# A change to a kernel

A Trainium2 kernel in raw Bass. Each change is traced through the code before it is run; then its result is given, and at the end why.

## The inputs

From the reference program:

~~~python
kernel_name = 'mk_cond_resid_d4_seqx_r2_4bebe5'
~~~

The reference program's inputs, by name, type and shape:

~~~text
x: float32 [32, 128, 2048]
cond_128: float32 [32, 128]
fside_S_0: float32 [128]
L0_cond_W0: float32 [128, 128]
L0_cond_b0: float32 [128]
L0_cond_W1: float32 [128, 128]
L0_cond_b1: float32 [128]
L0_cond_W2: float32 [128, 8]
L0_cond_b2: float32 [8]
L0_cond_weight: float32 [8, 128, 128, 1]
L0_cond_bias_k: float32 [8, 128]
L1_cond_weight: float32 [128, 32, 9]
L1_cond_c_weight: float32 [128, 128]
L2_cond_W0: float32 [128, 128]
L2_cond_b0: float32 [128]
L2_cond_W1: float32 [128, 128]
L2_cond_b1: float32 [128]
L2_cond_W2: float32 [128, 8]
L2_cond_b2: float32 [8]
L2_cond_weight: float32 [8, 128, 128, 1]
L2_cond_bias_k: float32 [8, 128]
L3_cond_W0: float32 [128, 128]
L3_cond_b0: float32 [128]
L3_cond_W1: float32 [128, 128]
L3_cond_b1: float32 [128]
L3_cond_W2: float32 [128, 8]
L3_cond_b2: float32 [8]
L3_cond_weight: float32 [8, 128, 128, 1]
L3_cond_bias_k: float32 [8, 128]
~~~

## The kernel

This version passes the check below.

~~~python
import itertools
from contextlib import ExitStack
import concourse.bass as bass
from concourse import mybir
F32 = mybir.dt.float32
F32R = mybir.dt.float32r
ALU = mybir.AluOpType
ACT = mybir.ActivationFunctionType
AX_X = mybir.AxisListType.X
P = 128
B = 32
L = 2048
K = 8
PH = 4
G = 4
CG = P // G
T = L // PH
TAPS = 9
SHIFTS = 3
TAPMATS = SHIFTS * PH
NL = 3
OG = 16
NOG = P // OG
HO = OG // G
LANES = 4
MIXES = NL * NOG
BY_SCALAR = [t % 2 == 0 or t in (9, 21) for t in range(MIXES)]
DIAGONAL = OG * (LANES - 1) + HO
DMA = 16
PAIR = 2
QUAD = 4
HALVES = 2
PER = PH // HALVES
YBUFS = 4
CONV_A = 18
LAG = 2
LAST_WAIT = 5
N_COND, N_B0, N_B1, N_W0 = 0, B, B + NL, B + 2 * NL
N_W1 = N_W0 + NL * P
N_W2 = N_W1 + NL * P
N_B2 = N_W2 + NL * K
N_ONES = N_B2 + K
NB = NL * B
NET_COLS = N_ONES + NB
def rows(g):
    return slice(CG * g, CG * (g + 1))
def wait(eng, semaphore, value):
    if value > 0:
        eng.wait_ge(semaphore, value)
def cond_resid_kernel(nc, x, net, consts, mix, bias, conv, c_weight, w3, out):
    with ExitStack() as ctx:
        def sb(name, shape, dt=F32):
            return ctx.enter_context(nc.sbuf_tensor(name, shape, dt))
        def sem(name):
            return ctx.enter_context(nc.semaphore(name))
        def two(name, shape, dt=F32):
            return [sb(f"{name}{j}", shape, dt) for j in range(2)]
        x_sb = two("x_sb", [P, G, T])
        x_hi = two("x_hi", [P, PER, T], F32R)
        x_lo = two("x_lo", [P, PER, T], F32R)
        x1_hi = two("x1_hi", [P, PH, T + 2], F32R)
        x1_lo = two("x1_lo", [P, PH, T + 2], F32R)
        x2_hi = two("x2_hi", [P, G, T], F32R)
        x2_lo = two("x2_lo", [P, G, T], F32R)
        y_all = sb("y_all", [P, YBUFS, PER, T])
        a0_hi = two("a0_hi", [P, G, P], F32R)
        a0_lo = two("a0_lo", [P, G, P], F32R)
        m_hi = two("m_hi", [P, G, P], F32R)
        m_lo = two("m_lo", [P, G, P], F32R)
        a0_rep = sb("a0_rep", [P, 2, G, PAIR, P])
        m_rep = sb("m_rep", [P, 2, G, PAIR, P])
        a0_all = sb("a0_all", [P, B, P])
        m_all = sb("m_all", [P, B, P])
        conv_hi = sb("conv_hi", [P, TAPMATS, P], F32R)
        conv_lo = sb("conv_lo", [P, TAPMATS, P], F32R)
        c0_all = sb("c0_all", [P, B])
        d_all = sb("d_all", [P, G, B])
        e_all = sb("e_all", [P, B])
        consts_sb = sb("consts_sb", [P, P + DIAGONAL + HO + 1 + CG])
        eye_sb, diagonal_sb = consts_sb[:, 0:P], consts_sb[:, P:P + DIAGONAL]
        mask_sb = consts_sb[:, P + DIAGONAL:P + DIAGONAL + HO]
        fside_sb = consts_sb[:, P + DIAGONAL + HO:P + DIAGONAL + HO + 1]
        eye32_sb = consts_sb[:, P + DIAGONAL + HO + 1:]
        a0_dram = nc.dram_tensor("a0_pairs", [B // PAIR, P, PAIR * P], F32).ap()
        d_dram = nc.dram_tensor("d_rows", [P, B], F32).ap()
        m_dram = nc.dram_tensor("m_pairs", [B // PAIR, P, PAIR * P], F32).ap()
        conv_f = sb("conv_f", [P, TAPMATS, P])
        cw_sb = sb("cw_sb", [P, P])
        d_sb = sb("d_sb", [P, B])
        bias_sb = sb("bias_sb", [K, NL, P])
        att3_diag = sb("att3_diag", [K, K, B])
        ones_k = sb("ones_k", [K, P])
        idle_sb = sb("idle_sb", [P, 2 * P], F32R)
        hid0 = sb("hid0", [P, NL, B])
        hid1 = sb("hid1", [P, NL, B])
        lmax = sb("lmax", [NB, 1])
        lsub = sb("lsub", [NB, K])
        lexp = sb("lexp", [NB, K])
        lsum = sb("lsum", [NB, 1])
        linv = sb("linv", [NB, 1])
        shares = sb("shares", [NB, LANES, K, HO])
        spread = sb("spread", [P, NL, B, HO])
        att_t = sb("att_t", [K, NL, B])
        c2_sb = sb("c2_sb", [P, B])
        c2_att = sb("c2_att", [P, K, B])
        m_flat = m_all[:].rearrange("p n m -> p (n m)")
        mix_f, mix_diagonal = [], []
        for flat in (m_flat[:, 0:2 * NOG * P], m_flat[:, 2 * NOG * P:], a0_rep[:].rearrange("p s g k m -> p (s g k m)")):
            at = flat.shape[1] - NOG * P
            mix_f.append(flat[:, at:].rearrange("p (g m) -> p g m", g=NOG))
            mix_diagonal.append([flat[:, first - skip:first - skip + G * (P + HO)].rearrange(
                "p (j m) -> p j m", j=G)[:, :, skip:skip + DIAGONAL]
                for first, skip in ((at, 0), (at + G * P + LANES * OG, P + HO - DIAGONAL))])
        rep_flat = m_rep[:].rearrange("p s g k m -> p (s g k m)")
        net_sb = rep_flat[:, 0:NET_COLS]
        w3_sb = rep_flat[:, K * P:2 * K * P].rearrange("p (k m) -> p k m", k=K)
        def x_parts(n, h):
            if n == 1:
                return x2_hi[1][:, PER * h:PER * (h + 1)], x2_lo[1][:, PER * h:PER * (h + 1)]
            return x_hi[h][:], x_lo[h][:]
        a23_all = [y_all[:].rearrange("p s q t -> p (s q t)").rearrange("p (n m) -> p n m", n=B), m_all]
        cond_sb = net_sb[:, N_COND:N_COND + B]
        w0_sb = net_sb[:, N_W0:N_W0 + NL * P].rearrange("p (n m) -> p n m", n=NL)
        w1_sb = net_sb[:, N_W1:N_W1 + NL * P].rearrange("p (n m) -> p n m", n=NL)
        w2_sb = net_sb[:, N_W2:N_W2 + NL * K].rearrange("p (n k) -> p n k", n=NL)
        b2_sb, ones_sb = net_sb[0:NL, N_B2:N_B2 + K], net_sb[0:NL, N_ONES:N_ONES + NB]
        b0_sb, b1_sb = net_sb[:, N_B0:N_B0 + NL], net_sb[:, N_B1:N_B1 + NL]
        def banks(name, n):
            return ctx.enter_context(nc.psum_tensor(name, [P, n, T], F32))
        cv_ps = banks("cv_ps", G)
        aux_ps = banks("aux_ps", G)
        net_loaded = sem("net_loaded")
        net2_loaded = sem("net2_loaded")
        consts_loaded = sem("consts_loaded")
        mix_loaded = [sem(f"mix_loaded{n}") for n in range(NL)]
        bias_loaded = sem("bias_loaded")
        c_weight_loaded = sem("c_weight_loaded")
        d_ready = sem("d_ready")
        d_saved = sem("d_saved")
        d_loaded = sem("d_loaded")
        conv_loaded = sem("conv_loaded")
        e_loaded = sem("e_loaded")
        x_loaded = [sem(f"x_loaded{j}") for j in range(2)]
        x_first = [sem(f"x_first{j}") for j in range(2)]
        a0_rep_loaded = [sem(f"a0_rep_loaded{j}") for j in range(2)]
        m_rep_loaded = [sem(f"m_rep_loaded{j}") for j in range(2)]
        stored = [sem(f"stored{j}") for j in range(YBUFS)]
        a0_saved = [sem(f"a0_saved{j}") for j in range(2)]
        m_saved = [sem(f"m_saved{j}") for j in range(2)]
        chain = sem("chain")
        pool_chain = sem("pool_chain")
        h_made = [sem(f"h{n}_made") for n in range(2)]
        gelus = [sem(f"gelus{n}") for n in range(2)]
        logits_made = sem("logits_made")
        logits_less_max = sem("logits_less_max")
        exp_done = sem("exp_done")
        shares_ready = sem("shares_ready")
        att_made = sem("att_made")
        ones_set = sem("ones_set")
        idle_set = sem("idle_set")
        att3_diag_ready = sem("att3_diag_ready")
        att_t_made = sem("att_t_made")
        att_t_ready = sem("att_t_ready")
        spread_ready = sem("spread_ready")
        mix_made = sem("mix_made")
        mix_eyed = [sem(f"mix_eyed{n}") for n in range(NL)]
        mix_out_v = sem("mix_out_v")
        mix_out_a = sem("mix_out_a")
        c_made = sem("c_made")
        bias_out = sem("bias_out")
        c2_att_ready = sem("c2_att_ready")
        e_made = sem("e_made")
        e_out = sem("e_out")
        m_made = sem("m_made")
        m_out = sem("m_out")
        zero_cols = sem("zero_cols")
        conv_split = sem("conv_split")
        a0_split = sem("a0_split")
        m_split = sem("m_split")
        x_hi_done = sem("x_hi_done")
        x_lo_done = sem("x_lo_done")
        l0_done = sem("l0_done")
        x1_hi_done = sem("x1_hi_done")
        x1_lo_done = sem("x1_lo_done")
        conv_done = sem("conv_done")
        x2_hi_done = sem("x2_hi_done")
        x2_lo_done = sem("x2_lo_done")
        y_done = sem("y_done")
        y_out = sem("y_out")
        last_out = sem("last_out")
        prep_ps = [cv_ps[:, 2, :], cv_ps[:, 3, :], cv_ps[:, 0, :], cv_ps[:, 1, :]]
        RING = len(prep_ps)
        mix_ps = [*prep_ps, aux_ps[:, 2, :], aux_ps[:, 3, :], aux_ps[:, 0, :]]
        MIX_RING = len(mix_ps)
        def mix_bank(t):
            return mix_ps[t % MIX_RING].rearrange("p (j b o) -> p b j o", j=G, b=B)
        def mix_columns(t):
            layer, u = t // NOG, t % NOG
            to = a0_all if layer == 0 else a23_all[layer - 1]
            return to[:, :, OG * u:OG * (u + 1)].rearrange("p b (j o) -> p b j o", j=G)
        def mix_taken(t):
            return mix_out_a if BY_SCALAR[t] else mix_out_v, sum(by == BY_SCALAR[t] for by in BY_SCALAR[:t + 1])
        h_ps = [[cv_ps[:, h, 0:B]] + [aux_ps[:, 2 * h + n, 0:B] for n in range(NL - 1)] for h in range(2)]
        logits_ps = cv_ps[:, 2, 0:K]
        att_ps = aux_ps[:, 0, 0:NB].rearrange("p (n b) -> p n b", b=B)
        att_t_ps = aux_ps[0:K, 1, 0:NB].rearrange("k (n b) -> k n b", b=B)
        c0_ps, d_ps, c2_ps, e_ps = (aux_ps[:, 1, P + B * i:P + B * (i + 1)] for i in range(4))
        att3_ps = aux_ps[:, 1, 2 * P:2 * P + K * B].rearrange("p (k n) -> p k n", k=K)
        block = ctx.enter_context(nc.Block())
        @block.sync
        def _(sp):
            def load_half(n, h):
                sp.dma_start(x_sb[n % 2][:, PER * h:PER * (h + 1)],
                             x[n, :, PER * h:PER * (h + 1), :]).then_inc(x_first[h], DMA)
            def load(n):
                wait(sp, x_lo_done, HALVES * (n - 1))
                sp.dma_start(x_sb[n % 2][:], x[n]).then_inc(x_loaded[n % 2], DMA)
            def save(src, scratch, first, last, saved):
                sp.dma_start(scratch[first:last].rearrange("q p x -> p q x"),
                             src[:, PAIR * first:PAIR * last, :].rearrange("p (q n) m -> p q (n m)",
                                                                           n=PAIR)).then_inc(saved, DMA)
            def replicate(scratch, dst, loaded, pair, phases):
                for p in phases:
                    sp.dma_start(dst[rows(p), pair % 2].rearrange("c g n m -> c g (n m)"),
                                 scratch[pair].rearrange("(g c) x -> c g x", g=G)).then_inc(loaded[pair % 2], DMA)
            def replicate_a0(pair, phases):
                if pair < B // PAIR:
                    sp.wait_ge(a0_saved[min(pair, 1)], DMA)
                    wait(sp, a0_split, 2 * PAIR * (pair - 1))
                    replicate(a0_dram, a0_rep, a0_rep_loaded, pair, phases)
            def replicate_m(pair, phases):
                if pair < B // PAIR:
                    sp.wait_ge(m_saved[min(PAIR * pair // QUAD, 1)], DMA)
                    wait(sp, m_split, 2 * PAIR * (pair - 1))
                    replicate(m_dram, m_rep, m_rep_loaded, pair, phases)
            def store_last(p):
                k = HALVES * (B - 1) + p // PER
                if p % 2 == 0:
                    sp.wait_ge(y_out, PH * (B - 1) + p // 2 + 1)
                else:
                    sp.wait_ge(last_out, p // 2 + 1)
                sp.dma_start(out[B - 1, :, p, :], y_all[:, k % YBUFS, p % PER]).then_inc(stored[k % YBUFS], DMA)
            def store(n, h):
                k = HALVES * n + h
                sp.wait_ge(y_out, PH * n + PER * (h + 1))
                sp.dma_start(out[n, :, PER * h:PER * (h + 1), :], y_all[:, k % YBUFS]).then_inc(stored[k % YBUFS], DMA)
            sp.dma_start(net_sb[:, :N_W1], net[:, :N_W1]).then_inc(net_loaded, DMA)
            sp.dma_start(net_sb[:, N_W1:], net[:, N_W1:]).then_inc(net2_loaded, DMA)
            sp.dma_start(mix_f[0], mix[:, 0]).then_inc(mix_loaded[0], DMA)
            sp.dma_start(consts_sb[:], consts).then_inc(consts_loaded, DMA)
            sp.dma_start(cw_sb[:], c_weight).then_inc(c_weight_loaded, DMA)
            for n in range(1, NL):
                sp.dma_start(mix_f[n], mix[:, n]).then_inc(mix_loaded[n], DMA)
            sp.dma_start(bias_sb[:], bias.rearrange("k (n m) -> k n m", n=NL)).then_inc(bias_loaded, DMA)
            load_half(0, 0)
            load_half(0, 1)
            sp.dma_start(w3_sb, w3.rearrange("p (k m) -> p k m", k=K)).then_inc(e_loaded, DMA)
            sp.dma_start(conv_f[:], conv).then_inc(conv_loaded, DMA)
            sp.wait_ge(d_ready, 1)
            sp.dma_start(d_dram, d_sb[:]).then_inc(d_saved, DMA)
            sp.wait_ge(*mix_taken(NOG - 2))
            sp.wait_ge(*mix_taken(NOG - 1))
            save(a0_all, a0_dram, 0, 1, a0_saved[0])
            replicate_a0(0, range(PH))
            load(1)
            save(a0_all, a0_dram, 1, B // PAIR, a0_saved[1])
            load(2)
            sp.wait_ge(d_saved, DMA)
            for p in range(PH):
                sp.dma_start(d_all[rows(p)], d_dram.rearrange("(g c) b -> c g b", g=G)).then_inc(d_loaded, DMA)
            sp.wait_ge(mix_made, MIXES)
            replicate_a0(1, range(PH))
            sp.wait_ge(m_out, 1)
            save(m_all, m_dram, 0, QUAD // PAIR, m_saved[0])
            sp.wait_ge(e_made, 1)
            sp.wait_ge(bias_out, 1)
            replicate_m(0, range(PH))
            load(3)
            sp.wait_ge(m_out, B // QUAD)
            save(m_all, m_dram, QUAD // PAIR, B // PAIR, m_saved[1])
            for n in range(B):
                part = range(PER * (n % 2), PER * (n % 2 + 1))
                replicate_a0(n // 2 + 2, part)
                replicate_m(n // 2 + 1, part)
                if n + 4 < B:
                    load(n + 4)
                if 0 <= n - 1 < B - 1:
                    store(n - 1, 0)
                    store(n - 1, 1)
            for p in range(PH):
                store_last(p)
            for j in range(YBUFS):
                parts = HALVES * B // YBUFS + (j in [(HALVES * (B - 1) + h) % YBUFS for h in range(HALVES)])
                sp.wait_ge(stored[j], DMA * parts)
        @block.tensor
        def _(pe):
            def hidden(layer, n):
                pe.wait_ge(net2_loaded if layer else net_loaded, DMA)
                if layer:
                    pe.wait_ge(gelus[0], n + 1)
                w, a = (w1_sb[:, n, :], hid0[:, n, :]) if layer else (w0_sb[:, n, :], cond_sb)
                pe.matmul(h_ps[layer][n], w, a, start=True, stop=True).then_inc(h_made[layer], 1)
            def logits():
                pe.matmul(logits_ps[0:NB], ones_sb, b2_sb, start=True, stop=False, skip_group_check=True)
                for n in range(NL):
                    pe.wait_ge(gelus[1], n + 1)
                    mm = pe.matmul(logits_ps[rows(n)], hid1[:, n, :], w2_sb[:, n, :], start=False, stop=True,
                                   skip_group_check=True)
                mm.then_inc(logits_made, 1)
            def attention():
                pe.wait_ge(consts_loaded, DMA)
                pe.wait_ge(shares_ready, 1)
                pe.matmul(att_ps.rearrange("p n b -> p (n b)"), shares[:].rearrange("q c k o -> q (c k o)"),
                          eye_sb[0:NB, 0:NB], start=True, stop=True).then_inc(att_made, 1)
                bias_d()
                pe.matmul(att_t_ps.rearrange("k n b -> k (n b)"), shares[:, 0, :, 0], eye_sb[0:NB, 0:NB], start=True,
                          stop=True).then_inc(att_t_made, 1)
            def fill(n):
                for _ in range(n):
                    pe.matmul(prep_ps[1][:, 0:2 * P], idle_sb[:, 0:P], idle_sb[:], start=True, stop=True)
            def bias_d():
                pe.wait_ge(c_weight_loaded, DMA)
                pe.matmul(d_ps, cw_sb[:], cond_sb, start=True, stop=True)
            def mixtures(c):
                for _ in range(c):
                    yield
                for t in range(c, MIXES, LANES):
                    layer, h = t // NOG, t % NOG // LANES
                    if t % NOG == 0:
                        pe.wait_ge(mix_eyed[layer], 2)
                        pe.wait_ge(spread_ready, layer + 1)
                    if MIX_RING <= t:
                        pe.wait_ge(*mix_taken(t - MIX_RING))
                    elif t == MIX_RING - 1:
                        pe.wait_ge(spread_ready, NL)
                    for j in range(G):
                        mm = pe.matmul(mix_ps[t % MIX_RING][:, P * j:P * (j + 1)], mix_f[layer][rows(c), G * h + j, :],
                                       spread[rows(c), layer].rearrange("p b o -> p (b o)"), start=True, stop=True)
                        if j == G - 1:
                            mm.then_inc(mix_made, 1)
                        yield
            def quad_product(m):
                if m == 0:
                    pe.wait_ge(*mix_taken(MIXES - 2))
                    pe.wait_ge(*mix_taken(MIXES - 1))
                wait(pe, m_out, m + 1 - RING)
                for k in range(QUAD):
                    n = QUAD * m + k
                    mm = pe.matmul(prep_ps[m % RING][:, P * k:P * (k + 1)], a23_all[0][:, n, :],
                                   a23_all[1][:, n, :], start=True, stop=True)
                mm.then_inc(m_made, 1)
            def biases():
                pe.wait_ge(bias_loaded, DMA)
                pe.wait_ge(ones_set, 1)
                pe.wait_ge(att3_diag_ready, 1)
                pe.wait_ge(d_ready, 1)
                pe.matmul(c0_ps, bias_sb[:, 0, :], att_t[:, 0, :], start=True, stop=True)
                pe.matmul(att3_ps.rearrange("p k n -> p (k n)"), ones_k[:], att3_diag[:].rearrange("j k n -> j (k n)"),
                          start=True, stop=True)
                pe.matmul(c2_ps, bias_sb[:, 1, :], att_t[:, 1, :], start=True, stop=True).then_inc(c_made, 1)
            def bias_e(options):
                if 0 in options:
                    pe.wait_ge(e_loaded, DMA)
                    pe.wait_ge(c2_att_ready, 1)
                    for n in range(1, NL):
                        pe.matmul(e_ps, bias_sb[:, n, :], att_t[:, n, :], start=(n == 1), stop=False)
                for k in options:
                    mm = pe.matmul(e_ps, w3_sb[:, k, :], c2_att[:, k, :], start=False, stop=(k == K - 1))
                return mm
            def layer0_steps(n, p):
                if n == 0 and p == 0:
                    pe.wait_ge(e_out, 1)
                pe.wait_ge(a0_split, 2 * (n + 1))
                wait(pe, y_out, PH * (n - 3) + p + 1)
                if n in (1, 2):
                    pe.wait_ge(x1_lo_done, PH * (n - 1) + p + 1)
                i, steps = 0, 3 * G
                for g in range(G):
                    h = g // PER
                    if g % PER == 0:
                        pe.wait_ge(x_lo_done, HALVES * n + h + 1)
                    hi, lo = x_parts(n, h)
                    for w, a in ((a0_hi, hi), (a0_lo, hi), (a0_hi, lo)):
                        mm = pe.matmul(aux_ps[:, p, :], w[n % 2][rows(p), g, :], a[rows(p), g % PER, :],
                                       start=(i == 0), stop=(i == steps - 1))
                        i += 1
                        if i == steps:
                            mm.then_inc(l0_done, 1)
                        yield
            def conv_steps(n, g):
                if n == 0 and g == 0:
                    pe.wait_ge(conv_split, 2)
                    pe.wait_ge(zero_cols, 4)
                    pe.wait_ge(m_out, B // QUAD)
                pe.wait_ge(x1_lo_done, PH * (n + 1))
                wait(pe, x2_lo_done, PH * (n - 1) + g + 1)
                i, steps = 0, 3 * TAPMATS
                for j in range(TAPMATS):
                    s, q = j // PH, j % PH
                    for w, a in ((conv_hi, x1_hi), (conv_lo, x1_hi), (conv_hi, x1_lo)):
                        mm = pe.matmul(cv_ps[:, g, :], w[rows(g), j, :], a[n % 2][rows(g), q, s:s + T],
                                       start=(i == 0), stop=(i == steps - 1))
                        i += 1
                        if i == steps:
                            mm.then_inc(conv_done, 1)
                        yield
            def out_bank(n, p):
                return (cv_ps if n == B - 1 else aux_ps)[:, p, :]
            def out_steps(n, p):
                pe.wait_ge(m_split, 2 * (n + 1))
                pe.wait_ge(x2_lo_done, PH * (n + 1))
                if n + 2 < B:
                    pe.wait_ge(x1_lo_done, PH * (n + 2) + p + 1)
                elif n + 2 == B:
                    pe.wait_ge(y_out, PH * (n - 1) + p + 1)
                i, steps = 0, 3 * G
                for g in range(G):
                    for w, a in ((m_hi, x2_hi), (m_lo, x2_hi), (m_hi, x2_lo)):
                        mm = pe.matmul(out_bank(n, p), w[n % 2][rows(p), g, :], a[n % 2][rows(p), g, :],
                                       start=(i == 0), stop=(i == steps - 1))
                        i += 1
                        if i == steps:
                            mm.then_inc(y_done, 1)
                        yield
            def lane(g):
                for _ in range(LAG * g):
                    yield
                for n in range(B - 1):
                    yield from layer0_steps(n + 1, g)
                    conv = conv_steps(n, g)
                    if 0 < n < B - 2:
                        yield from itertools.islice(conv, CONV_A)
                        yield from out_steps(n - 1, g)
                    yield from conv
                yield from out_steps(B - 3, g)
                yield from conv_steps(B - 1, g)
                yield from out_steps(B - 2, g)
                for _ in range(LAST_WAIT - LAG * g):
                    yield
                yield from out_steps(B - 1, g)
            def in_turn(quads, steps=None):
                for _ in itertools.count() if steps is None else range(steps):
                    if not sum([next(q, True) is None for q in quads]):
                        break
            pe.wait_ge(idle_set, 1)
            fill(7)
            for n in range(NL):
                hidden(0, n)
            for n in range(NL):
                hidden(1, n)
            logits()
            fill(8)
            attention()
            mixing = [mixtures(c) for c in range(LANES)]
            in_turn(mixing, 3 * G)
            biases()
            in_turn(mixing, 2 * G)
            bias_e(range(0, 4))
            in_turn(mixing)
            bias_e(range(4, K)).then_inc(e_made, 1)
            for m in range(4):
                quad_product(m)
            in_turn([layer0_steps(0, p) for p in range(PH)])
            for m in range(4, B // QUAD):
                quad_product(m)
            in_turn([lane(g) for g in range(G)])
        @block.scalar
        def _(act):
            def gelu(layer, n):
                bias, to = ((b0_sb, hid0), (b1_sb, hid1))[layer]
                act.wait_ge(h_made[layer], n + 1)
                nc.scalar.activation(to[:, n, :], h_ps[layer][n], ACT.Gelu, bias=bias[:, n:n + 1]).then_inc(gelus[layer], 1)
            def mix_evacuate(t):
                act.wait_ge(mix_made, t + 1)
                nc.scalar.activation(mix_columns(t), mix_bank(t), ACT.Identity).then_inc(mix_out_a, 1)
            for layer in range(2):
                for n in range(NL):
                    gelu(layer, n)
            act.wait_ge(logits_less_max, 1)
            nc.scalar.activation(lexp[:], lsub[:], ACT.Exp, accum_out=lsum[:]).then_inc(exp_done, 1)
            def split_second_x_hi(h):
                act.wait_ge(x_loaded[1], DMA)
                act.wait_ge(x_hi_done, HALVES + h)
                nc.scalar.activation(x_parts(1, h)[0], x_sb[1][:, PER * h:PER * (h + 1)],
                                     ACT.Identity).then_inc(x_hi_done, 1)
            def x1_out(n, phases=range(PH)):
                for p in phases:
                    act.wait_ge(l0_done, PH * n + p + 1)
                    nc.scalar.activation(x1_hi[n % 2][:, p, 1:T + 1], aux_ps[:, p, :], ACT.Identity,
                                         bias=c0_all[:, n:n + 1]).then_inc(x1_hi_done, 1)
            def x2_out(n):
                if n == 0:
                    act.wait_ge(d_loaded, PH * DMA)
                for g in range(G):
                    act.wait_ge(conv_done, PH * n + g + 1)
                    nc.scalar.activation(x2_hi[n % 2][:, g, :], cv_ps[:, g, :], ACT.Identity,
                                         bias=d_all[:, g, n:n + 1]).then_inc(x2_hi_done, 1)
            def evacuate_y(n, phases=range(PH)):
                for p in phases:
                    k = HALVES * n + p // PER
                    if p % PER == 0:
                        wait(act, stored[k % YBUFS], DMA * (k // YBUFS))
                    act.wait_ge(y_done, PH * n + p + 1)
                    bank = cv_ps if n == B - 1 else aux_ps
                    nc.scalar.activation(y_all[:, k % YBUFS, p % PER, :], bank[:, p, :], ACT.Identity,
                                         bias=e_all[:, n:n + 1]).then_inc(y_out, 1)
            def m_evacuate(m):
                act.wait_ge(m_made, m + 1)
                nc.scalar.activation(m_all[:, QUAD * m:QUAD * (m + 1), :].rearrange("p n m -> p (n m)"),
                                     prep_ps[m % RING], ACT.Identity).then_inc(m_out, 1)
            for t in range(MIXES):
                if BY_SCALAR[t]:
                    mix_evacuate(t)
            for m in range(3):
                m_evacuate(m)
            split_second_x_hi(0)
            m_evacuate(3)
            split_second_x_hi(1)
            act.wait_ge(bias_out, 1)
            x1_out(0)
            for m in range(4, B // QUAD):
                m_evacuate(m)
            for n in range(B):
                if 0 < n:
                    x2_out(n - 1)
                if n + 1 < B:
                    x1_out(n + 1)
                if n == 1:
                    act.wait_ge(e_out, 1)
                if 0 < n < B - 2:
                    evacuate_y(n - 1)
            evacuate_y(B - 3)
            x2_out(B - 1)
            evacuate_y(B - 2)
            evacuate_y(B - 1, range(0, PH, 2))
        @block.gpsimd
        def _(pool):
            nc.gpsimd.memset(ones_k[:], 1.0).then_inc(ones_set, 1)
            for j in range(2):
                for buf in (x1_hi[j], x1_lo[j]):
                    nc.gpsimd.memset(buf[:, :, 0:T + 2:T + 1].bitcast(F32), 0.0).then_inc(zero_cols, 1)
            def add_identity(n):
                pool.wait_ge(mix_loaded[n], DMA)
                for diagonal in mix_diagonal[n]:
                    nc.gpsimd.tensor_tensor(diagonal, diagonal, diagonal_sb.unsqueeze(1).to_broadcast([P, G, DIAGONAL]),
                                            ALU.add).then_inc(mix_eyed[n], 1)
            def split_first_x(h):
                pool.wait_ge(x_first[h], DMA)
                src, (hi, lo) = x_sb[0][:, PER * h:PER * (h + 1)], x_parts(0, h)
                nc.gpsimd.tensor_copy(hi, src).then_inc(x_hi_done, 1)
                pool.wait_ge(x_hi_done, h + 1)
                nc.gpsimd.tensor_tensor(lo, src, hi.bitcast(F32), ALU.subtract).then_inc(x_lo_done, 1)
            def split_a0(n):
                pair = n // PAIR
                src = a0_rep[:, pair % 2, :, n % PAIR, :]
                pool.wait_ge(a0_rep_loaded[pair % 2], DMA * PH * (pair // 2 + 1))
                wait(pool, l0_done, PH * (n - 1))
                nc.gpsimd.tensor_copy(a0_hi[n % 2][:], src).then_inc(a0_split, 1)
                pool.wait_ge(a0_split, 2 * n + 1)
                nc.gpsimd.tensor_tensor(a0_lo[n % 2][:], src, a0_hi[n % 2][:].bitcast(F32),
                                        ALU.subtract).then_inc(a0_split, 1)
            def split_m(n):
                pair = n // PAIR
                src = m_rep[:, pair % 2, :, n % PAIR, :]
                pool.wait_ge(m_rep_loaded[pair % 2], DMA * PH * (pair // 2 + 1))
                wait(pool, y_done, PH * (n - 1))
                nc.gpsimd.tensor_copy(m_hi[n % 2][:], src).then_inc(m_split, 1)
                pool.wait_ge(m_split, 2 * n + 1)
                nc.gpsimd.tensor_tensor(m_lo[n % 2][:], src, m_hi[n % 2][:].bitcast(F32),
                                        ALU.subtract).then_inc(m_split, 1)
            pool.wait_ge(consts_loaded, DMA)
            pool.wait_ge(shares_ready, 1)
            for n in range(1, NL):
                add_identity(n)
            for h in range(HALVES):
                split_first_x(h)
            pool.wait_ge(conv_loaded, DMA)
            for q in range(PH):
                centre = conv_f[:, PH + q, rows(q)]
                nc.gpsimd.tensor_tensor(centre, centre, eye32_sb, ALU.add).then_inc(pool_chain, 1)
            pool.wait_ge(pool_chain, PH)
            nc.gpsimd.tensor_copy(conv_hi[:], conv_f[:]).then_inc(conv_split, 1)
            pool.wait_ge(conv_split, 1)
            nc.gpsimd.tensor_tensor(conv_lo[:], conv_f[:], conv_hi[:].bitcast(F32), ALU.subtract).then_inc(conv_split, 1)
            split_a0(0)
            split_a0(1)
            for n in range(B):
                if n + 2 < B:
                    split_a0(n + 2)
                split_m(n)
        @block.vector
        def _(dve):
            steps = [0]
            def after(ins):
                steps[0] += 1
                ins.then_inc(chain, 1)
                dve.wait_ge(chain, steps[0])
            def mix_evacuate(t):
                dve.wait_ge(mix_made, t + 1)
                nc.vector.tensor_copy(mix_columns(t), mix_bank(t)).then_inc(mix_out_v, 1)
            def split_x_lo(n, h):
                dve.wait_ge(x_hi_done, HALVES * n + h + 1)
                wait(dve, x_lo_done, (HALVES + h) * (n == 1))
                hi, lo = x_parts(n, h)
                nc.vector.tensor_tensor(lo, x_sb[n % 2][:, PER * h:PER * (h + 1)], hi.bitcast(F32),
                                        ALU.subtract).then_inc(x_lo_done, 1)
            def split_x_hi(n, h):
                dve.wait_ge(x_loaded[n % 2], DMA * ((n + 1) // 2 if n % 2 else n // 2))
                wait(dve, l0_done, PH * (n if n > 2 else 1))
                dve.wait_ge(x_hi_done, HALVES * n + h)
                nc.vector.tensor_copy(x_hi[h][:], x_sb[n % 2][:, PER * h:PER * (h + 1)]).then_inc(x_hi_done, 1)
            def split_x(n, h):
                split_x_hi(n, h)
                split_x_lo(n, h)
            def x1_out(n):
                for p in range(PH):
                    dve.wait_ge(x1_hi_done, PH * n + p + 1)
                    nc.vector.scalar_tensor_tensor(x1_lo[n % 2][:, p, 1:T + 1], aux_ps[:, p, :], c0_all[:, n:n + 1],
                                                   x1_hi[n % 2][:, p, 1:T + 1].bitcast(F32), ALU.add,
                                                   ALU.subtract).then_inc(x1_lo_done, 1)
            def x2_out(n):
                if n == 0:
                    dve.wait_ge(d_loaded, PH * DMA)
                for g in range(G):
                    dve.wait_ge(x2_hi_done, PH * n + g + 1)
                    nc.vector.scalar_tensor_tensor(x2_lo[n % 2][:, g, :], cv_ps[:, g, :], d_all[:, g, n:n + 1],
                                                   x2_hi[n % 2][:, g, :].bitcast(F32), ALU.add,
                                                   ALU.subtract).then_inc(x2_lo_done, 1)
            def spread_shares(layer):
                nc.vector.tensor_tensor(spread[:, layer], att_ps[:, layer, :].unsqueeze(2).to_broadcast([P, B, HO]),
                                        mask_sb.unsqueeze(1).to_broadcast([P, B, HO]), ALU.mult).then_inc(spread_ready, 1)
            nc.vector.memset(idle_sb[:].bitcast(F32), 0.0).then_inc(idle_set, 1)
            dve.wait_ge(logits_made, 1)
            after(nc.vector.tensor_reduce(lmax[:], logits_ps[0:NB], AX_X, ALU.max))
            nc.vector.tensor_tensor(lsub[:], logits_ps[0:NB], lmax[:].to_broadcast([NB, K]),
                                    ALU.subtract).then_inc(logits_less_max, 1)
            dve.wait_ge(consts_loaded, DMA)
            dve.wait_ge(mix_loaded[0], DMA)
            for diagonal in mix_diagonal[0]:
                nc.vector.tensor_tensor(diagonal, diagonal, diagonal_sb.unsqueeze(1).to_broadcast([P, G, DIAGONAL]),
                                        ALU.add).then_inc(mix_eyed[0], 1)
            dve.wait_ge(exp_done, 1)
            after(nc.vector.reciprocal(linv[:], lsum[:]))
            nc.vector.tensor_scalar(shares[:], lexp[:].unsqueeze(1).unsqueeze(3).to_broadcast([NB, LANES, K, HO]), linv[:],
                                    None, ALU.mult).then_inc(shares_ready, 1)
            dve.wait_ge(att_made, 1)
            for layer in range(NL):
                spread_shares(layer)
            dve.wait_ge(att_t_made, 1)
            nc.vector.tensor_copy(att_t[:], att_t_ps).then_inc(att_t_ready, 1)
            nc.vector.tensor_tensor(att3_diag[:], att_t_ps[:, 2, :].unsqueeze(1).to_broadcast([K, K, B]),
                                    eye_sb[0:K, 0:K].unsqueeze(2).to_broadcast([K, K, B]),
                                    ALU.mult).then_inc(att3_diag_ready, 1)
            nc.vector.tensor_scalar(d_sb[:], d_ps, fside_sb, None, ALU.add).then_inc(d_ready, 1)
            for t in range(2 * LANES):
                if not BY_SCALAR[t]:
                    mix_evacuate(t)
            dve.wait_ge(c_made, 1)
            nc.vector.tensor_copy(c0_all[:], c0_ps).then_inc(bias_out, 1)
            after(nc.vector.tensor_copy(c2_sb[:], c2_ps))
            nc.vector.tensor_tensor(c2_att[:], att3_ps, c2_sb[:].unsqueeze(1).to_broadcast([P, K, B]),
                                    ALU.mult).then_inc(c2_att_ready, 1)
            for t in range(2 * LANES, MIXES):
                if not BY_SCALAR[t]:
                    mix_evacuate(t)
            dve.wait_ge(e_made, 1)
            nc.vector.tensor_copy(e_all[:], e_ps).then_inc(e_out, 1)
            split_x_lo(1, 0)
            split_x_lo(1, 1)
            dve.wait_ge(bias_out, 1)
            x1_out(0)
            split_x(2, 0)
            split_x(2, 1)
            for n in range(B + 1):
                if 0 < n:
                    x2_out(n - 1)
                if n + 1 < B:
                    x1_out(n + 1)
                if 2 < n + 2 < B:
                    split_x(n + 2, 0)
                    split_x(n + 2, 1)
            for p in range(1, PH, 2):
                k = HALVES * (B - 1) + p // PER
                dve.wait_ge(stored[k % YBUFS], DMA * (k // YBUFS))
                dve.wait_ge(y_done, PH * (B - 1) + p + 1)
                nc.vector.tensor_scalar(y_all[:, k % YBUFS, p % PER, :], cv_ps[:, p, :], e_all[:, B - 1:B], None,
                                        ALU.add).then_inc(last_out, 1)
_INS = ["x", "net", "consts", "mix", "bias", "conv", "c_weight", "w3"]
def kernel(**inputs):
    import numpy as np
    import concourse.bacc as bacc
    from concourse.bass_utils import run_bass_kernel_spmd
    a = {n: np.asarray(v) for n, v in inputs.items()}
    layers = ("L0", "L2", "L3")
    def stack(name, axis):
        return np.stack([a[f"{n}_cond_{name}"] for n in layers], axis=axis)
    taps = a["L1_cond_weight"].reshape(G, CG, CG, TAPS)
    conv = np.zeros((G, CG, SHIFTS, PH, PH, CG), np.float32)
    for s in range(SHIFTS):
        for q in range(PH):
            for p in range(PH):
                k = PH * (s - 1) + q - p + TAPS // 2
                if 0 <= k < TAPS:
                    conv[:, :, s, q, p, :] = taps[:, :, :, k].transpose(0, 2, 1)
    def by_columns(m):
        return m.reshape(K, 2, LANES, G, HO, P).transpose(2, 0, 4, 1, 3, 5).reshape(P, NOG, P)
    w = [a[f"{n}_cond_weight"][..., 0] for n in layers]
    laid = {
        "x": a["x"].reshape(B, G, CG, T, PH).transpose(0, 4, 2, 1, 3).reshape(B, P, G, T),
        "net": np.concatenate([a["cond_128"].T, stack("b0", 1), stack("b1", 1), stack("W0", 1).reshape(P, NL * P),
                               stack("W1", 1).reshape(P, NL * P), stack("W2", 1).reshape(P, NL * K),
                               np.concatenate([np.concatenate([stack("b2", 0), np.eye(NL, dtype=np.float32).repeat(B, 1)],
                                                              axis=1),
                                               np.zeros((P - NL, K + NB), np.float32)])], axis=1),
        "consts": np.concatenate([np.eye(P, dtype=np.float32), np.eye(LANES * OG, DIAGONAL, dtype=np.float32).reshape(
                                      LANES, 1, OG, DIAGONAL)[:, :, :HO].repeat(K, 1).reshape(P, DIAGONAL),
                                  np.tile(np.eye(HO, dtype=np.float32), (LANES * K, 1)),
                                  a["fside_S_0"].reshape(P, 1),
                                  np.tile(np.eye(CG, dtype=np.float32), (G, 1))], axis=1),
        "mix": np.stack([by_columns(w[0]), by_columns(w[1].transpose(0, 2, 1)), by_columns(w[2])], axis=1),
        "bias": stack("bias_k", 1).reshape(K, NL * P),
        "w3": w[2].transpose(2, 0, 1).reshape(P, K * P),
        "conv": conv.reshape(P, TAPMATS, P),
        "c_weight": a["L1_cond_c_weight"].T,
    }
    nc = bacc.Bacc("TRN2", target_bir_lowering=False, num_devices=1)
    arrays, args = {}, []
    for name in _INS:
        v = np.ascontiguousarray(laid[name])
        arrays[f"in_{name}_dram"] = v
        args.append(nc.dram_tensor(f"in_{name}_dram", v.shape, mybir.dt.from_np(v.dtype), kind="ExternalInput").ap())
    args.append(nc.dram_tensor("out_dram", (B, P, PH, T), F32, kind="ExternalOutput").ap())
    cond_resid_kernel(nc, *args)
    got = run_bass_kernel_spmd(nc, [arrays], core_ids=[0]).results[0]["out_dram"]
    return np.ascontiguousarray(got.transpose(0, 1, 3, 2)).reshape(B, P, L)
~~~

## The check

Each version is built for the chip and then run in the instruction-level simulator with its race detector on. The run must end, and the outputs must be finite and agree with the reference within bounds. A version can fail by a data race, a semaphore race, a deadlock, NaN or inf, wrong values, a read of memory that it has not written, or a refusal by the build. The simulator fills memory that was never written with NaN and refuses most reads of bytes that still belong to an earlier tile.

## Change 1, to the kernel above

~~~diff
--- before.py
+++ after.py
@@ -189,7 +189,7 @@
         y_out = sem("y_out")
         last_out = sem("last_out")
         prep_ps = [cv_ps[:, 2, :], cv_ps[:, 3, :], cv_ps[:, 0, :], cv_ps[:, 1, :]]
-        RING = len(prep_ps)
+        pair_ps = [*prep_ps, *(aux_ps[:, p, :] for p in range(PH))]
         mix_ps = [*prep_ps, aux_ps[:, 2, :], aux_ps[:, 3, :], aux_ps[:, 0, :]]
         MIX_RING = len(mix_ps)
         def mix_bank(t):
@@ -200,6 +200,8 @@
             return to[:, :, OG * u:OG * (u + 1)].rearrange("p b (j o) -> p b j o", j=G)
         def mix_taken(t):
             return mix_out_a if BY_SCALAR[t] else mix_out_v, sum(by == BY_SCALAR[t] for by in BY_SCALAR[:t + 1])
+        def l0_bank(n, p):
+            return (aux_ps if n else cv_ps)[:, p, :]
         h_ps = [[cv_ps[:, h, 0:B]] + [aux_ps[:, 2 * h + n, 0:B] for n in range(NL - 1)] for h in range(2)]
         logits_ps = cv_ps[:, 2, 0:K]
         att_ps = aux_ps[:, 0, 0:NB].rearrange("p (n b) -> p n b", b=B)
@@ -343,10 +345,9 @@
                 if m == 0:
                     pe.wait_ge(*mix_taken(MIXES - 2))
                     pe.wait_ge(*mix_taken(MIXES - 1))
-                wait(pe, m_out, m + 1 - RING)
                 for k in range(QUAD):
                     n = QUAD * m + k
-                    mm = pe.matmul(prep_ps[m % RING][:, P * k:P * (k + 1)], a23_all[0][:, n, :],
+                    mm = pe.matmul(pair_ps[m][:, P * k:P * (k + 1)], a23_all[0][:, n, :],
                                    a23_all[1][:, n, :], start=True, stop=True)
                 mm.then_inc(m_made, 1)
             def biases():
@@ -368,11 +369,11 @@
                     mm = pe.matmul(e_ps, w3_sb[:, k, :], c2_att[:, k, :], start=False, stop=(k == K - 1))
                 return mm
             def layer0_steps(n, p):
-                if n == 0 and p == 0:
-                    pe.wait_ge(e_out, 1)
+                if p == 0 and n < 2:
+                    pe.wait_ge(m_out, B // QUAD if n else PH)
                 pe.wait_ge(a0_split, 2 * (n + 1))
                 wait(pe, y_out, PH * (n - 3) + p + 1)
-                if n in (1, 2):
+                if n == 2:
                     pe.wait_ge(x1_lo_done, PH * (n - 1) + p + 1)
                 i, steps = 0, 3 * G
                 for g in range(G):
@@ -381,7 +382,7 @@
                         pe.wait_ge(x_lo_done, HALVES * n + h + 1)
                     hi, lo = x_parts(n, h)
                     for w, a in ((a0_hi, hi), (a0_lo, hi), (a0_hi, lo)):
-                        mm = pe.matmul(aux_ps[:, p, :], w[n % 2][rows(p), g, :], a[rows(p), g % PER, :],
+                        mm = pe.matmul(l0_bank(n, p), w[n % 2][rows(p), g, :], a[rows(p), g % PER, :],
                                        start=(i == 0), stop=(i == steps - 1))
                         i += 1
                         if i == steps:
@@ -458,11 +459,9 @@
             bias_e(range(0, 4))
             in_turn(mixing)
             bias_e(range(4, K)).then_inc(e_made, 1)
-            for m in range(4):
+            for m in range(B // QUAD):
                 quad_product(m)
             in_turn([layer0_steps(0, p) for p in range(PH)])
-            for m in range(4, B // QUAD):
-                quad_product(m)
             in_turn([lane(g) for g in range(G)])
         @block.scalar
         def _(act):
@@ -486,7 +485,7 @@
             def x1_out(n, phases=range(PH)):
                 for p in phases:
                     act.wait_ge(l0_done, PH * n + p + 1)
-                    nc.scalar.activation(x1_hi[n % 2][:, p, 1:T + 1], aux_ps[:, p, :], ACT.Identity,
+                    nc.scalar.activation(x1_hi[n % 2][:, p, 1:T + 1], l0_bank(n, p), ACT.Identity,
                                          bias=c0_all[:, n:n + 1]).then_inc(x1_hi_done, 1)
             def x2_out(n):
                 if n == 0:
@@ -507,7 +506,7 @@
             def m_evacuate(m):
                 act.wait_ge(m_made, m + 1)
                 nc.scalar.activation(m_all[:, QUAD * m:QUAD * (m + 1), :].rearrange("p n m -> p (n m)"),
-                                     prep_ps[m % RING], ACT.Identity).then_inc(m_out, 1)
+                                     pair_ps[m], ACT.Identity).then_inc(m_out, 1)
             for t in range(MIXES):
                 if BY_SCALAR[t]:
                     mix_evacuate(t)
@@ -516,10 +515,10 @@
             split_second_x_hi(0)
             m_evacuate(3)
             split_second_x_hi(1)
+            for m in range(4, B // QUAD):
+                m_evacuate(m)
             act.wait_ge(bias_out, 1)
             x1_out(0)
-            for m in range(4, B // QUAD):
-                m_evacuate(m)
             for n in range(B):
                 if 0 < n:
                     x2_out(n - 1)
@@ -615,7 +614,7 @@
             def x1_out(n):
                 for p in range(PH):
                     dve.wait_ge(x1_hi_done, PH * n + p + 1)
-                    nc.vector.scalar_tensor_tensor(x1_lo[n % 2][:, p, 1:T + 1], aux_ps[:, p, :], c0_all[:, n:n + 1],
+                    nc.vector.scalar_tensor_tensor(x1_lo[n % 2][:, p, 1:T + 1], l0_bank(n, p), c0_all[:, n:n + 1],
                                                    x1_hi[n % 2][:, p, 1:T + 1].bitcast(F32), ALU.add,
                                                    ALU.subtract).then_inc(x1_lo_done, 1)
             def x2_out(n):
~~~

### Trace

1. The hunks in order.
 - `RING` goes; `pair_ps` is added with eight banks: cv2, cv3, cv0, cv1, aux0, aux1, aux2, aux3.
 - `l0_bank(n, p)` is added: cv bank p for n = 0, aux bank p for n > 0.
 - `quad_product` loses `wait(pe, m_out, m + 1 - RING)` and writes `pair_ps[m]`.
 - `layer0_steps` loses `pe.wait_ge(e_out, 1)`. It gains `m_out` waits (4 for n = 0, 8 for n = 1, at p = 0), and its `x1_lo_done` wait is kept for n = 2 only.
 - The layer-0 matmul writes `l0_bank`.
 - On PE, all eight quads come before layer 0 of sample 0.
 - ScalarE's `x1_out` reads `l0_bank`; `m_evacuate` reads `pair_ps[m]`; quads 4 to 7 are evacuated before `x1_out(0)`.
 - VectorE's `x1_out` reads `l0_bank`.

2. Names and shapes. `RING` was used in `quad_product`, `m_evacuate` and its own definition, and both uses are replaced. `MIX_RING` is separate. Each `pair_ps[m]` is [128, 512] fp32, one 2 KiB bank. Slices `P * k:P * (k + 1)` for k = 0..3 fill columns 0 to 511. Eight banks hold m = 0..7, so no index overruns. SBUF does not change. TensorE writes PSUM, and ScalarE and VectorE read it, all legal.

3. Is the removed `m_out` wait still needed for bank reuse between quads? Each quad now has its own bank, so no quad overwrites an earlier one. What remains is each bank's earlier user.

4. Earlier mixture users. `MIX_RING` is 7, over cv2, cv3, cv0, cv1, aux2, aux3, aux0. The last mixtures per bank are t = 17 cv1, 18 aux2, 19 aux3, 20 aux0, 21 cv2, 22 cv3, 23 cv0. At m = 0 the PE waits for `mix_taken(22)` (`mix_out_a`, which covers 18, 20, 21, 22) and `mix_taken(23)` (`mix_out_v`, which covers 17, 19, 23). The counts are cumulative on engines whose queues the Trainium skill's PSUM page calls strict FIFO. All seven banks are free before quad 0. `att_ps` in aux0 was read by `spread_shares`, far earlier on VectorE. These banks close.

5. The eighth bank is aux1, outside the mixture ring. It holds `att_t_ps`, `c0_ps`, `d_ps`, `c2_ps`, `e_ps` and `att3_ps`. The definition `aux_ps[:, 1, P + B * i:P + B * (i + 1)]` puts `e_ps` (i = 3) at columns 224 to 255. Quad 5 writes `pair_ps[5]` = aux1, and its k = 1 matmul writes columns 128 to 255 there, over `e_ps`. `att3_ps` is at columns 256 to 511, written by k = 2 and 3.

6. Reads of aux1 other than `e_ps`. VectorE copies `att_t_ps`, adds to `d_ps`, copies `c0_ps` and `c2_ps`, and multiplies `att3_ps` into `c2_att`. All of these come before `for t in range(2 * LANES, MIXES)`, so mixture 23's evacuation follows them in VectorE's FIFO. The PE's wait for `mix_taken(23)` covers them.

7. Is the read of `e_ps` also covered? VectorE's lines after the mixtures are `dve.wait_ge(e_made, 1)` and `nc.vector.tensor_copy(e_all[:], e_ps).then_inc(e_out, 1)`. This copy stands after mixture 23's copy, so `mix_out_v` reaching its last count says nothing about it. PE's lines are `bias_e(range(4, K)).then_inc(e_made, 1)`, then quads 0 to 7. `e_made` orders PE's matmul before the read, but not the read before later PE writes.

8. The PE waits between `e_made` and quad 5: only the two `mix_taken` waits at m = 0. Quads 1 to 4 now wait for nothing, because `m_out` is gone there, and ScalarE's `m_out` would not carry VectorE's `e_out` anyway. The new `m_out` wait of `layer0_steps(0, 0)` comes after all eight quads. The removed `pe.wait_ge(e_out, 1)` was the only PE wait on that copy before any write to aux1; the other wait on `e_out` is ScalarE's at n = 1. So the VectorE read of aux1 columns 224 to 255 and the PE write of the same columns have no order.

9. How near are they in time? After `e_made` and mixture 23's copy VectorE needs one [128, 32] PSUM copy. PE has quads 0 to 4, twenty matmuls, ahead of quad 5. The copy is likely to finish first, so the values would probably be right in an ordinary run. Still, only queue lengths separate them, with no semaphore. The Trainium skill's PSUM page says that TensorE writes and VectorE reads of one bank and quadrant must be guarded by semaphore, and a collision is not arbitrated.

10. Layer 0 of sample 0 in cv banks. Quads 0 to 3 used cv2, cv3, cv0, cv1. Lane p = 0 runs first in `in_turn` and waits `m_out` ≥ 4, i.e. evacuations 0 to 3 done. PE order carries this to p = 1..3. This closes.

11. Layer 0 of sample 1 in aux banks. `pe.wait_ge(m_out, 8)` at p = 0, again the first lane, covers the evacuations of aux0 to aux3. Sample 0 no longer sits in aux, so its dropped `x1_lo_done` wait is not needed. Sample 2 waits `x1_lo_done` ≥ 4 + p + 1, covering sample 1's reads of bank p. Sample 3 waits `y_out` ≥ p + 1, and `out_steps(0, p)` waited `x1_lo_done` ≥ 8 + p + 1. Closed by these waits.

12. `conv_steps(0, g)` writes cv bank g, which holds layer 0 of sample 0. It waits `x1_lo_done` ≥ 4; each VectorE `x1_out` follows ScalarE's through `x1_hi_done`, so all eight reads are done. A middle trip, n = 5, uses aux for layer 0 and is unchanged. At the end, `out_bank(31, p)` is cv, also unchanged.

13. Deadlock. ScalarE runs evacuations 0 to 2, `split_second_x_hi(0)`, 3, `split_second_x_hi(1)`, 4 to 7, then `x1_out(0)`. PE finishes all quads without waiting for these. The splits need `x_loaded[1]` and GpSimd's first splits, neither of which needs layer 0. `load(1)` has wait value 0. PE's `m_out` ≥ 4 is then met. SP's `m_out` ≥ 8 is met earlier than before. No cycle.

14. `m_all` in place. Quad m reads samples 4m..4m+3 of `m_all`, and `m_evacuate(m)` overwrites just those after `m_made` ≥ m + 1. `a23_all[0]` lies in `y_all`, first rewritten after `y_done`, long after the quads. Both close.

15. Weighing. One fault stands: quad 5's write of aux1 against VectorE's copy of `e_ps`, unordered on every schedule since no wait joins them. A detector that goes by ordering should report it when quad 5 runs. The only route to a pass is a detector that looks at actual overlap in time, since the copy likely ends well before quad 5. The forecast is a data race.

Verdict before the run: it fails with a data race (chance of passing: 10 in 100).

### Result

The version failed with a data race.

~~~text
PsumBankConflict: PSUM bank conflict (core 0): PE WRITE(aux_ps) and the earlier DVE READ(aux_ps) both use PSUM bank 5, partitions 0-31, and nothing orders them: the earlier instruction is DVE instruction #27 and engine PE is only synchronized with DVE instructions through #26.
Prior Instruction I-10854 : DVE TensorCopy wait:S[e_made]>=1 out=[dt.float32@e_all_set:[[32, 128], [1, 32]]] in=[dt.float32@aux_ps_set+736:[[2048, 128], [1, 32]]]  update:S[e_out]++1
Current Instruction I-731 :  PE Matmult out=[dt.float32@aux_ps_set+512:[[2048, 128], [1, 128]]] in=[dt.float32@m_all_set+2560:[[4096, 128], [1, 128]], dt.float32@y_all_set+2560:[[4096, 128], [1, 128]]] start_tensor_calc=True stop_tensor_calc=True tile_size=(128, 128) tile_position=(0, 0) 
~~~

## Trying a fix

Steps 5 to 8 found this fault. The read at `aux_ps_set+736` is `e_ps`, columns 224 to 255 of aux1; the write at `+512` is quad 5's first matmul, conflicting by bank. PE knows DVE through #26 and the copy is #27, so PE needs `e_out` before quad 5.

~~~diff
--- before.py
+++ after.py
@@ -346,4 +346,6 @@
                     pe.wait_ge(*mix_taken(MIXES - 2))
                     pe.wait_ge(*mix_taken(MIXES - 1))
+                if pair_ps[m] is pair_ps[len(prep_ps) + 1]:
+                    pe.wait_ge(e_out, 1)
                 for k in range(QUAD):
                     n = QUAD * m + k
~~~

The test holds only for m = 5, so PE waits there for `e_out`, which the copy of `e_ps` raises, before any write to aux1. That copy needs only `e_made` and VectorE's earlier mixture copies, none of which waits for a quad, so no cycle forms. The other seven banks are freed by the `mix_taken` waits. The remaining risk is a second bank conflict hidden by the first, in layer 0 of samples 0 or 1, but steps 10 to 12 hold there. Chance of passing: 93 in 100.

The patched version passed the check.

The run confirms that `e_out` before quad 5 supplies the missing order and that no further fault shows; the patched version was not run on a chip. The patch cures the fault and gives up only the overlap of that `e_ps` copy with quad 5 and the TensorE work queued behind it. "before any write to aux1" is too wide: TensorE wrote `e_ps` there itself; the wait precedes the quads' writes. The same wait would also do just ahead of the `for k in range(QUAD)` loop at m = 4.

## Why change 1 failed

The deciding rule is ordering per PSUM bank and quadrant, which the Trainium skill's PSUM page states. Before the change, `layer0_steps(0, 0)` waited for `e_out`, and TensorE's queue carried that order to the next write to aux1, in `layer0_steps(0, 1)`.

On a chip the missing order is real: a late copy could collide or read overwritten data. Twenty matmuls stand between, so the copy likely ends first; not run.

The trace in hindsight. The forecast of the trace was right. Steps 7 and 8 decided it: `mix_out_v` "says nothing about it", and no TensorE wait on `e_out` precedes quad 5.

Step 8 has one false reason: "Quads 1 to 4 now wait for nothing, because `m_out` is gone there". The old value `m + 1 - RING` is at most 0 for m = 1 to 3, so of these four only quad 4 lost a wait (value 1).

Step 5 looked to the k = 1 matmul, which does overlap `e_ps`. The report came one matmul earlier, at k = 0, whose columns 0 to 127 are disjoint from 224 to 255 but share the bank. The lists of aux1's users in steps 5 and 6 are also incomplete: `h_ps[0][2]` lies there too and ScalarE's `gelu(0, 2)` reads it, but TensorE's wait on `gelus[0]` in `hidden(1, 2)` covers that read.

The result settles step 15's doubt: the detector judged by ordering. The patched version passed with one wait added, in keeping with step 15's "One fault stands".

To carry over. When a change moves PSUM writes into a bank with earlier users, or drops a wait ahead of such writes, list every access by another engine to any columns of that bank in the quadrants written. For the last one on each engine, check that the new write is ordered after it, directly or through other engines' waits, by a semaphore count that is reached only once that access has completed; a wait met by the instruction just before it is not enough.
